# A change to a kernel

A Trainium2 kernel in raw Bass. Each change is traced through the code before it is run; then its result is given, and at the end why.

## The inputs

From the reference program:

~~~python
kernel_name = 'mk_perceiver_d1_seqx_r8_3b9205'
~~~

The reference program's inputs, by name, type and shape:

~~~text
x: float32 [32, 64, 512]
ctx_4096: float32 [32, 128, 512]
L0_xattn_Wq_d: float32 [512, 64]
L0_xattn_W_qk: float32 [64, 512]
L0_xattn_Wkv_d: float32 [512, 32]
L0_xattn_Wv_u: float32 [32, 512]
L0_attn_Wqkv: float32 [512, 384]
L0_attn_bqkv: float32 [384]
L0_attn_Wo: float32 [128, 512]
L0_attn_bo: float32 [512]
L0_ffn_weight: float32 [512, 512]
L0_ffn_hadamard: float32 [512, 512]
~~~

## The kernel

This version passes the check below. Parts that the changes do not touch are left out, as marked.

~~~python
from contextlib import ExitStack
import numpy as np
import concourse.bass as bass
from concourse import mybir
F32 = mybir.dt.float32
BF16 = mybir.dt.bfloat16
ALU = mybir.AluOpType
ACT = mybir.ActivationFunctionType
AX = mybir.AxisListType
P = 128
B, SQ, SKV, E = 32, 64, 128, 512
PAIRS = B // 2
EC = E // P
NH, LAT = 16, 32
LQ = E // 8
D2 = E // 4
# ... lines 17 to 22 stand in the diff
            return ctx.enter_context(nc.sbuf_tensor(name, shape, dt))
        def sem(name):
            return ctx.enter_context(nc.semaphore(name))
        wq_raw = sb("wq_raw", [P, EC, LQ])
        wq_c = sb("wq_c", [P, EC, LQ])
        wkv4 = sb("wkv4", [P, EC, 4, LAT])
        wqk2 = sb("wqk2", [P, E])
        wv_bd = sb("wv_bd", [P, EC, P])
        wqkv_s = sb("wqkv_s", [P, EC, 3 * D2])
        b_qkv = sb("b_qkv", [P, 3])
        wo_s = sb("wo_s", [P, E])
# ... lines 34 to 40 left out
        tern_t = sb("tern_t", [P, EC, E], BF16)
# ... lines 42 to 46 left out
        scale_row = sb("scale_row", [P, E])
        ident = sb("ident", [P, P])
        ident_b = sb("ident_b", [P, P], BF16)
        mean_w = sb("mean_w", [P, P])
        power = sb("power", [P, 1])
        score_scale = sb("score_scale", [P, 1])
        xt = sb("xt", [P, 2, EC, P])
        ct = sb("ct", [P, 2, EC, 2 * SKV])
        xr = sb("xr", [P, 2, E])
        stat1 = sb("stat1", [P, 6])
        mv1 = sb("mv1", [P, 2])
        var1 = sb("var1", [P, 1])
        rstd1 = sb("rstd1", [P, 1])
        rstd1_d = sb("rstd1_d", [P, 2])
        cq = sb("cq", [P, P])
        ckv_t = sb("ckv_t", [P, 2, SKV])
        q_t = sb("q_t", [P, 2, EC, SQ])
        ckv_n = sb("ckv_n", [P, 2, LAT + 1])
        mx = sb("mx", [P, 2, 8])
        prob = sb("prob", [P, 2, 8, SKV])
        prob_t = sb("prob_t", [P, 2, 8, P])
        rsum = sb("rsum", [P, 2, 8, 1])
        u_n = sb("u_n", [P, NH * LAT])
        u_t = sb("u_t", [P, EC, P])
        x2 = sb("x2", [P, E])
        stat2 = sb("stat2", [P, 6])
        mv2 = sb("mv2", [P, 2])
        aux2 = sb("aux2", [P, 2])
        rstd2 = sb("rstd2", [P, 1])
        x2n = sb("x2n", [P, E])
        x2b = sb("x2b", [P, E])
        x2t = sb("x2t", [P, EC, P])
        q2 = sb("q2", [P, P])
        k2 = sb("k2", [P, P])
        v2 = sb("v2", [P, P])
        mx2 = sb("mx2", [P, 1])
        s2s = sb("s2s", [P, SQ])
        p2 = sb("p2", [P, P])
        sum2 = sb("sum2", [P, 1])
        rsum2 = sb("rsum2", [P, 1])
        p2t = sb("p2t", [P, P])
        o2t = sb("o2t", [P, P])
        x3 = sb("x3", [P, 2, E])
        stat3 = sb("stat3", [P, 6])
        mv3 = sb("mv3", [P, 2])
        aux3 = sb("aux3", [P, 2])
        rstd3 = sb("rstd3", [P, 1])
        x3n = sb("x3n", [P, E])
        x3t = sb("x3t", [P, EC, P])
        amax = sb("amax", [P, 1])
        qscale = sb("qscale", [P, 1])
        qinv = sb("qinv", [P, 1])
        z = sb("z", [P, E])
        qi = sb("qi", [P, E], BF16)
        qi_t = sb("qi_t", [P, EC, P], BF16)
        prod = sb("prod", [P, E])
        res = sb("res", [P, 2, E])
        ps = ctx.enter_context(nc.psum_tensor("ps", [P, 8, 512], F32))
        W0, W1, W2, W3 = 4, 5, 6, 7
        bank0b = ps[:, W0, :].bitcast(BF16)
        qit_bank = ps[:, W3, :].bitcast(BF16)[:, 0:E]
        ld_w = {k: sem("ld_" + k) for k in ("wq", "wkv", "wqk", "wv", "wqkv", "b", "wo", "w", "had")}
        ld_xt = [sem(f"ld_xt{i}") for i in range(2)]
        ld_ct = [sem(f"ld_ct{i}") for i in range(2)]
        ld_xr = [sem(f"ld_xr{i}") for i in range(2)]
        res_free = [sem(f"res_free{i}") for i in range(2)]
# ... lines 113 to 119 left out
        made = {k: sem("made_" + k) for k in names}
        read = {k: sem("read_" + k) for k in names}
        pt_made, pt_read = sem("pt_made"), [sem("pt_read_act"), sem("pt_read_dve")]
        done = {k: sem("done_" + k) for k in (
            "stat1", "mv1", "var1", "rstd1", "rstd1d", "mx", "exp", "rsum", "stat2", "mv2", "aux2", "rstd2", "x2n",
            "x2b", "mx2", "s2s", "exp2", "rsum2", "stat3", "mv3", "aux3", "rstd3", "x3n", "amax", "qscale", "qinv", "z",
            "qi", "res")}
        def after(eng, s, pair, per=1):
            if isinstance(pair, int) and pair < 0:
                return
            eng.wait_ge(s, (pair + 1) * per)
# ... lines 131 to 141 left out
        def pt_copy(eng, copy, a, g):
            eng.wait_ge(pt_made, a * 4 + g + 1)
            after(eng, made["u"], a - 1)
            return copy(prob_t[:, g // 2, 4 * (g % 2):4 * (g % 2) + 4, :],
                        ps[:, g, :].rearrange("p (i t) -> p i t", i=4))
        block = ctx.enter_context(nc.Block())
        @block.sync
        def _(sp):
# ... lines 150 to 161 left out
            for r in range(4):
                sp.dma_start(wkv4[:, :, r, :], wkv_d.rearrange("(c p) n -> p c n", p=P)).then_inc(ld_w["wkv"], 16)
            for r in range(2):
                sp.dma_start(wqk2[64 * r:64 * r + 64, :], w_qk).then_inc(ld_w["wqk"], 16)
            load(1, 1)
            sp.wait_ge(zero_wv, 1)
            for r in range(4):
                sp.dma_start(wv_bd[32 * r:32 * r + 32, :, 32 * r:32 * r + 32],
                             wv_u.rearrange("l (c r d) -> l c r d", c=EC, r=4)[:, :, r, :]).then_inc(ld_w["wv"], 16)
            sp.dma_start(w_rows[:], weight.rearrange("(c p) n -> p c n", p=P)).then_inc(ld_w["w"], 16)
            for s in range(3):
                sp.dma_start(b_qkv[:, s:s + 1], bqkv.rearrange("(s p o) -> s p o", p=P, o=1)[s]).then_inc(ld_w["b"], 16)
            sp.dma_start(bo_row[:], bo.rearrange("(o n) -> o n", o=1).to_broadcast([P, E])).then_inc(ld_w["b"], 16)
            sp.dma_start(wo_s[:], wo).then_inc(ld_w["wo"], 16)
            sp.dma_start(wqkv_s[:], wqkv.rearrange("(c p) n -> p c n", p=P)).then_inc(ld_w["wqkv"], 16)
            sp.dma_start(had_s[:], hadamard.rearrange("(c p) n -> p c n", p=P)).then_inc(ld_w["had"], 16)
            load(2, 0)
            load(3, 1)
            with sp.Fori(2, PAIRS // 2) as j:
# ... lines 181 to 184 left out
            for p in range(PAIRS - 4, PAIRS):
                store(p, p % 2)
            for par in range(2):
                sp.wait_ge(res_free[par], 16 * (1 + PAIRS // 2))
        @block.gpsimd
        def _(pool):
            nc.gpsimd.memset(mean_w[:], 1.0 / E).then_inc(consts_set, 1)
            nc.gpsimd.memset(power[:], -0.5).then_inc(consts_set, 1)
            nc.gpsimd.memset(score_scale[:], float(LAT) ** -0.5).then_inc(consts_set, 1)
            nc.gpsimd.memset(ckv_n[:], 1.0).then_inc(consts_set, 1)
            nc.gpsimd.memset(wv_bd[:], 0.0).then_inc(zero_wv, 1)
            nc.gpsimd.memset(ident[:], 0.0).then_inc(ident_set, 1)
            nc.gpsimd.memset(ident_b[:], 0.0).then_inc(ident_set, 1)
            nc.gpsimd.memset(p2[:], 0.0).then_inc(consts_set, 1)
            pool.wait_ge(ident_set, 2)
            for m in (ident, ident_b):
                nc.gpsimd.affine_select(out=m[:], in_=m[:], compare_op=ALU.not_equal, fill=1.0, base=0,
                                        pattern=[[-1, P]], channel_multiplier=1).then_inc(ident_set, 1)
# ... lines 203 to 315 stand in the diff
            V = nc.vector
            dve.wait_ge(mean_made, 1)
            V.tensor_tensor(wq_c[:], wq_raw[:], ps[:, W0, 0:LQ].unsqueeze(1).to_broadcast([P, EC, LQ]),
                            ALU.subtract).then_inc(wq_ready, 1)
            dve.wait_ge(ld_w["w"], 16)
            V.tensor_reduce(w_abs[:], w_rows[:], AX.X, ALU.add, apply_absolute_value=True).then_inc(wabs_done, 1)
            dve.wait_ge(wabs_done, 1)
            V.tensor_scalar(w_scale[:], w_abs[:], 1.0 / E, FLOOR, ALU.mult, ALU.max).then_inc(wscale_done, 1)
            dve.wait_ge(wscale_done, 1)
            V.tensor_scalar(w_half[:], w_scale[:], 0.5, None, ALU.mult)
            V.tensor_scalar(w_nhalf[:], w_scale[:], -0.5, None, ALU.mult).then_inc(whalf_done, 1)
            V.tensor_copy(w_wide[:], w_scale[:].unsqueeze(2).to_broadcast([P, EC, P])).then_inc(wide_done, 1)
            dve.wait_ge(whalf_done, 1)
            for c in range(EC):
                if c:
                    dve.wait_ge(tern_done, c)
                V.tensor_scalar(w_neg[:], w_rows[:, c, :], w_nhalf[:, c:c + 1], None, ALU.is_lt).then_inc(neg_done, 1)
                dve.wait_ge(neg_done, c + 1)
                V.scalar_tensor_tensor(tern[:, c, :], w_rows[:, c, :], w_half[:, c:c + 1], w_neg[:], ALU.is_gt,
                                       ALU.subtract).then_inc(tern_done, 1)
            dve.wait_ge(ld_w["b"], 64)
            V.tensor_copy(bv_wide[:], b_qkv[:, 2:3].to_broadcast([P, P])).then_inc(bvw_done, 1)
            for c in range(EC):
                dve.wait_ge(ternt_made, c + 1)
                V.tensor_copy(tern_t[:, c, :], bank0b[:, 0:E] if c % 2 == 0 else ps[:, W1, :].bitcast(BF16)[:, 0:E])\
                    .then_inc(ternt_read, 1)
            dve.wait_ge(row_made, 1)
            V.tensor_copy(scale_row[:], ps[:, W2, :]).then_inc(row_read, 1)
            dve.wait_ge(cb_made, 1)
            V.tensor_tensor(const_row[:], ps[:, W3, :], bo_row[:], ALU.add).then_inc(const_ready, 1)
            def stats(src, stat, mv, aux, key, pair):
                V.bn_stats(stat[:], src).then_inc(done["stat" + key], 1)
                dve.wait_ge(ld_w["w"], 16)
                after(dve, done["stat" + key], pair)
                V.bn_aggr(mv[:], stat[:]).then_inc(done["mv" + key], 1)
                after(dve, done["mv" + key], pair)
# ... lines 352 to 441 stand in the diff
            pe.wait_ge(consts_set, 5)
            pe.wait_ge(ld_w["wq"], 16)
            for c in range(EC):
                mm = pe.matmul(ps[:, W0, 0:LQ], mean_w[:], wq_raw[:, c, :], start=(c == 0), stop=(c == EC - 1))
            mm.then_inc(mean_made, 1)
            pe.wait_ge(ident_set, 4)
            pe.wait_ge(wq_ready, 1)
            for c in range(EC):
                pe.wait_ge(tern_done, EC)
                if c >= 2:
                    pe.wait_ge(ternt_read, c - 1)
                bank = bank0b if c % 2 == 0 else ps[:, W1, :].bitcast(BF16)
                for o in range(EC):
                    mm = pe.transpose(bank[:, o * P:(o + 1) * P], tern[:, o, c * P:(c + 1) * P], ident_b[:])
                mm.then_inc(ternt_made, 1)
            pe.wait_ge(wide_done, 1)
            for o in range(EC):
                mm = pe.matmul(ps[:, W2, o * P:(o + 1) * P], w_wide[:, o, :], ident[:], start=True, stop=True)
            mm.then_inc(row_made, 1)
            pe.wait_ge(bvw_done, 1)
            pe.wait_ge(ld_w["wo"], 16)
            pe.matmul(ps[:, W3, :], bv_wide[:], wo_s[:], start=True, stop=True).then_inc(cb_made, 1)
            pe.wait_ge(ternt_read, EC)
            pe.wait_ge(row_read, 1)
# ... lines 466 to 527 stand in the diff
                        mm = pe.matmul(ps[:, r, 256 * bb + P * h:256 * bb + P * h + P],
                                       q_t[g, bb, 2 * h:2 * h + 2, :].rearrange("p c q -> p (c q)"),
# ... lines 530 to 641 stand in the diff
    import concourse.bacc as bacc
    from concourse.bass_utils import run_bass_kernel_spmd
    x = np.asarray(x)
    cx = np.asarray(ctx_4096)
    x_rows = np.ascontiguousarray(x.reshape(PAIRS, P, E))
    x_cols = np.ascontiguousarray(x.reshape(PAIRS, P, EC, P).transpose(0, 3, 2, 1))
    ctx_cols = np.ascontiguousarray(cx.reshape(PAIRS, 2 * SKV, EC, P).transpose(0, 3, 2, 1))
    named = [("x_rows", x_rows), ("x_cols", x_cols), ("ctx_cols", ctx_cols), ("wq_d", L0_xattn_Wq_d),
             ("w_qk", L0_xattn_W_qk), ("wkv_d", L0_xattn_Wkv_d), ("wv_u", L0_xattn_Wv_u), ("wqkv", L0_attn_Wqkv),
             ("bqkv", L0_attn_bqkv), ("wo", L0_attn_Wo), ("bo", L0_attn_bo), ("weight", L0_ffn_weight),
# ... lines 652 to 658 left out
    args.append(nc.dram_tensor("y", (PAIRS, P, E), F32, kind="ExternalOutput").ap())
    perceiver_kernel(nc, *args)
    r = run_bass_kernel_spmd(nc, [arrays], core_ids=[0])
    return r.results[0]["y"].reshape(B, SQ, E)
~~~

## The check

Each version is built for the chip and then run in the instruction-level simulator with its race detector on. The run must end, and the outputs must be finite and agree with the reference within bounds. A version can fail by a data race, a semaphore race, a deadlock, NaN or inf, wrong values, a read of memory that it has not written, or a refusal by the build. The simulator fills memory that was never written with NaN and refuses most reads of bytes that still belong to an earlier tile.

## Change 1, to the kernel above

~~~diff
--- before.py
+++ after.py
@@ -17,6 +17,7 @@
 EPS = 1e-5
 ROUND = 1.5 * 2.0 ** 23
 QMAX, QMIN, FLOOR = 7.0, -8.0, 1e-5
+PT_ACT, PT_DVE = (0, 1, 2), (3,)
 def perceiver_kernel(nc, x_rows, x_cols, ctx_cols, wq_d, w_qk, wkv_d, wv_u, wqkv, bqkv, wo, bo, weight, hadamard, out):
     with ExitStack() as ctx:
         def sb(name, shape, dt=F32):
@@ -203,113 +204,115 @@
             pool.wait_ge(consts_set, 5)
             for par in range(2):
                 nc.gpsimd.memset(res[:, par, 0:1], 0.0).then_inc(res_free[par], 16)
-            def body(n, k, par, A, Bp, C1, C2):
-                a, b, d = n, n - 1, n - 3
-                if A:
-                    after(pool, done["var1"], a)
-                    after(pool, done["rstd1d"], a - 1)
+            def body(n, k, par, has_n, has_n1, has_n2, has_n3):
+                n1, n2, n3 = n - 1, n - 2, n - 3
+                if has_n2:
+                    after(pool, done["aux3"], n2)
+                    after(pool, made["x3t"], n2 - 1)
+                    nc.gpsimd.tensor_tensor(rstd3[:], aux3[:, 0:1], power[:], ALU.pow).then_inc(done["rstd3"], 1)
+                    pool.wait_ge(consts_set, 5)
+                    after(pool, done["rstd3"], n2)
+                    nc.gpsimd.tensor_scalar(x3n[:], x3[:, par], aux3[:, 1:2], rstd3[:], ALU.add, ALU.mult)\
+                        .then_inc(done["x3n"], 1)
+                if has_n:
+                    after(pool, done["var1"], n)
+                    after(pool, done["rstd1d"], n - 1)
                     nc.gpsimd.tensor_tensor(rstd1[:], var1[:], power[:], ALU.pow).then_inc(done["rstd1"], 1)
-                    after(pool, done["rstd1"], a)
-                    after(pool, done["exp"], a - 1, 2)
+                    after(pool, done["rstd1"], n)
+                    after(pool, done["exp"], n - 1, 2)
                     for bb in range(2):
                         for half in range(2):
                             rows = slice(64 * bb, 64 * bb + 64)
                             last = nc.gpsimd.tensor_tensor(rstd1_d[64 * half:64 * half + 64, bb:bb + 1],
                                                            rstd1[rows, :], score_scale[rows, :], ALU.mult)
                     last.then_inc(done["rstd1d"], 1)
-                    after(pool, done["rstd1d"], a)
-                if Bp:
-                    after(pool, done["aux2"], b)
-                    after(pool, made["x2t"], b - 1)
+                    after(pool, done["rstd1d"], n)
+                if has_n3:
+                    after(pool, read["int"], n3)
+                    pool.wait_ge(res_free[1 - par], (k - 1 if par == 0 else k) * 16)
+                    nc.gpsimd.tensor_tensor(res[:, 1 - par], prod[:], x3[:, 1 - par], ALU.add).then_inc(done["res"], 1)
+                if has_n1:
+                    after(pool, done["aux2"], n1)
+                    after(pool, made["x2t"], n1 - 1)
                     nc.gpsimd.tensor_tensor(rstd2[:], aux2[:, 0:1], power[:], ALU.pow).then_inc(done["rstd2"], 1)
                     pool.wait_ge(consts_set, 5)
-                    after(pool, done["rstd2"], b)
+                    after(pool, done["rstd2"], n1)
                     nc.gpsimd.tensor_scalar(x2n[:], x2[:], aux2[:, 1:2], rstd2[:], ALU.add, ALU.mult)\
                         .then_inc(done["x2n"], 1)
-                    if isinstance(b, int) and b == 0:
+                    if isinstance(n1, int) and n1 == 0:
                         pool.wait_ge(const_ready, 1)
-                    after(pool, read["wo"], b - 1)
+                    after(pool, read["wo"], n1 - 1)
                     nc.gpsimd.tensor_tensor(x2b[:], x2[:], const_row[:], ALU.add).then_inc(done["x2b"], 1)
-                if C2:
-                    after(pool, read["int"], d)
-                    pool.wait_ge(res_free[1 - par], (k - 1 if par == 0 else k) * 16)
-                    nc.gpsimd.tensor_tensor(res[:, 1 - par], prod[:], x3[:, 1 - par], ALU.add).then_inc(done["res"], 1)
-                if Bp:
-                    after(pool, done["aux3"], b)
-                    after(pool, made["x3t"], b - 1)
-                    nc.gpsimd.tensor_tensor(rstd3[:], aux3[:, 0:1], power[:], ALU.pow).then_inc(done["rstd3"], 1)
-                    pool.wait_ge(consts_set, 5)
-                    after(pool, done["rstd3"], b)
-                    nc.gpsimd.tensor_scalar(x3n[:], x3[:, 1 - par], aux3[:, 1:2], rstd3[:], ALU.add, ALU.mult)\
-                        .then_inc(done["x3n"], 1)
             pipeline(pool, body)
         @block.scalar
         def _(act):
             def copy(dst, src):
                 return nc.scalar.activation(dst, src, ACT.Copy)
-            def exp_b(a, bb):
-                act.wait_ge(read["s"], a * 2 + 1 + bb)
+            def exp_a(n, bb):
+                act.wait_ge(read["s"], n * 2 + 1 + bb)
                 nc.scalar.activation(prob[:, bb], prob[:, bb], ACT.Exp, scale=rstd1_d[:, bb:bb + 1])\
                     .then_inc(done["exp"], 1)
-            def body(n, k, par, A, Bp, C1, C2):
-                a, b, c = n, n - 1, n - 2
-                if A:
-                    after(act, made["cq"], a)
-                    after(act, made["qt"], a - 1)
-                    copy(cq[:], ps[:, W0, 0:P]).then_inc(read["cq"], 1)
-                if Bp:
-                    after(act, made["ut"], b)
-                    after(act, made["xo"], b - 1)
-                    copy(u_t[:], ps[:, W1, :].rearrange("p (c t) -> p c t", c=EC)).then_inc(read["ut"], 1)
-                if A:
-                    after(act, made["ckvt"], a)
-                    after(act, made["s"], a - 1)
-                    copy(ckv_t[:], ps[:, W2, 0:2 * SKV].rearrange("p (b k) -> p b k", b=2)).then_inc(read["ckvt"], 1)
-                    after(act, made["qt"], a)
-                    copy(q_t[:], ps[:, W1, :].rearrange("p (c b q) -> p b c q", c=EC, b=2)).then_inc(read["qt"], 1)
-                    after(act, made["ckvn"], a)
-                    after(act, made["u"], a - 1)
+            def body(n, k, par, has_n, has_n1, has_n2, has_n3):
+                n1, n2 = n - 1, n - 2
+                if has_n:
+                    after(act, made["cq"], n)
+                    after(act, made["qt"], n - 1)
+                    copy(cq[:], ps[:, W2, 0:P]).then_inc(read["cq"], 1)
+                if has_n2:
+                    after(act, made["p2t"], n2)
+                    after(act, made["o2t"], n2 - 1)
+                    copy(p2t[:], ps[:, W1, 0:P]).then_inc(read["p2t"], 1)
+                    after(act, made["o2t"], n2)
+                    after(act, made["wo"], n2 - 1)
+                    copy(o2t[:], ps[:, W2, 0:P]).then_inc(read["o2t"], 1)
+                if has_n:
+                    after(act, made["ckvt"], n)
+                    after(act, made["s"], n - 1)
+                    copy(ckv_t[:], ps[:, W0, 0:2 * SKV].rearrange("p (b k) -> p b k", b=2)).then_inc(read["ckvt"], 1)
+                if has_n1:
+                    for g in PT_ACT:
+                        pt_copy(act, copy, n1, g).then_inc(pt_read[0], 1)
+                if has_n:
+                    after(act, made["qt"], n)
+                    copy(q_t[:], ps[:, W2, :].rearrange("p (c b q) -> p b c q", c=EC, b=2)).then_inc(read["qt"], 1)
+                    after(act, made["ckvn"], n)
+                    after(act, made["u"], n - 1)
                     copy(ckv_n[:, :, 0:LAT], ps[:, W2, 0:2 * LAT].rearrange("p (b l) -> p b l", b=2))\
                         .then_inc(read["ckvn"], 1)
-                if Bp:
-                    after(act, made["x2t"], b)
-                    after(act, made["qkv"], b - 1)
-                    copy(x2t[:], ps[:, W3, :].rearrange("p (c t) -> p c t", c=EC)).then_inc(read["x2t"], 1)
-                    after(act, made["qkv"], b)
-                    if isinstance(b, int) and b == 0:
+                if has_n1:
+                    after(act, made["ut"], n1)
+                    after(act, made["xo"], n1 - 1)
+                    copy(u_t[:], ps[:, W0, :].rearrange("p (c t) -> p c t", c=EC)).then_inc(read["ut"], 1)
+                if has_n2:
+                    after(act, made["x3t"], n2)
+                    after(act, made["had"], n2 - 1)
+                    copy(x3t[:], ps[:, W1, :].rearrange("p (c t) -> p c t", c=EC)).then_inc(read["x3t"], 1)
+                if has_n1:
+                    after(act, made["x2t"], n1)
+                    after(act, made["qkv"], n1 - 1)
+                    copy(x2t[:], ps[:, W2, :].rearrange("p (c t) -> p c t", c=EC)).then_inc(read["x2t"], 1)
+                if has_n:
+                    after(act, done["rstd1d"], n)
+                    exp_a(n, 0)
+                if has_n1:
+                    after(act, made["qkv"], n1)
+                    if isinstance(n1, int) and n1 == 0:
                         act.wait_ge(ld_w["b"], 64)
-                    after(act, made["s2"], b - 1)
-                    after(act, made["o2t"], b - 1)
+                    after(act, made["s2"], n1 - 1)
+                    after(act, made["o2t"], n1 - 1)
                     nc.scalar.activation(q2[:], ps[:, W0, 0:P], ACT.Identity, bias=b_qkv[:, 0:1])
                     nc.scalar.activation(k2[:], ps[:, W0, P:2 * P], ACT.Identity, bias=b_qkv[:, 1:2])
                     copy(v2[:], ps[:, W0, 2 * P:3 * P]).then_inc(read["qkv"], 1)
-                if C1:
-                    after(act, made["x3t"], c)
-                    after(act, made["had"], c - 1)
-                    copy(x3t[:], ps[:, W1, :].rearrange("p (c t) -> p c t", c=EC)).then_inc(read["x3t"], 1)
-                if Bp:
-                    after(act, done["s2s"], b)
-                    after(act, made["p2t"], b - 1)
-                    after(act, done["rsum2"], b - 1)
+                    after(act, done["s2s"], n1)
+                    after(act, made["p2t"], n1 - 1)
+                    after(act, done["rsum2"], n1 - 1)
                     for bb in range(2):
                         h = slice(64 * bb, 64 * bb + 64)
                         last = nc.scalar.activation(p2[h, h], s2s[h, :], ACT.Exp, scale=float(D2) ** -0.5,
                                                     accum_out=sum2[h, :])
                         last.then_inc(done["exp2"], 1)
-                    after(act, made["p2t"], b)
-                    after(act, made["o2t"], b - 1)
-                    copy(p2t[:], ps[:, W1, 0:P]).then_inc(read["p2t"], 1)
-                if A:
-                    after(act, done["rstd1d"], a)
-                    exp_b(a, 0)
-                if Bp:
-                    after(act, made["o2t"], b)
-                    after(act, made["wo"], b - 1)
-                    copy(o2t[:], ps[:, W2, 0:P]).then_inc(read["o2t"], 1)
-                if A:
-                    exp_b(a, 1)
-                    for g in range(3):
-                        pt_copy(act, copy, a, g).then_inc(pt_read[0], 1)
+                if has_n:
+                    exp_a(n, 1)
             pipeline(act, body)
         @block.vector
         def _(dve):
@@ -352,90 +355,95 @@
                 after(dve, done["x" + key + "n"], pair - 1)
                 V.tensor_scalar(aux[:, 1:2], mv[:, 0:1], -1.0, None, ALU.mult)
                 V.tensor_scalar(aux[:, 0:1], mv[:, 1:2], EPS, None, ALU.add).then_inc(done["aux" + key], 1)
-            def body(n, k, par, A, Bp, C1, C2):
-                a, b, c, d = n, n - 1, n - 2, n - 3
-                if Bp:
-                    u = ps[:, W1:W2 + 1, 0:8 * (LAT + 1)].rearrange("p b (h l) -> p b h l", h=8)
-                    after(dve, made["u"], b)
-                    V.reciprocal(rsum[:], u[:, :, :, LAT:LAT + 1]).then_inc(done["rsum"], 1)
-                    after(dve, done["rsum"], b)
-                    after(dve, made["ut"], b - 1)
-                    V.tensor_tensor(u_n[:].rearrange("p (b h l) -> p b h l", b=2, h=8), u[:, :, :, 0:LAT],
-                                    rsum[:].to_broadcast([P, 2, 8, LAT]), ALU.mult).then_inc(read["u"], 1)
-                if C2:
-                    after(dve, made["qit"], d)
-                    after(dve, made["int"], d - 1)
+            def body(n, k, par, has_n, has_n1, has_n2, has_n3):
+                n1, n2, n3 = n - 1, n - 2, n - 3
+                if has_n2:
+                    after(dve, done["exp2"], n2, 2)
+                    after(dve, read["wo"], n2 - 1)
+                    V.reciprocal(rsum2[:], sum2[:]).then_inc(done["rsum2"], 1)
+                if has_n3:
+                    after(dve, made["had"], n3)
+                    V.tensor_reduce(amax[:], ps[:, W3, :], AX.X, ALU.max, apply_absolute_value=True)\
+                        .then_inc(done["amax"], 1)
+                    after(dve, done["amax"], n3)
+                    after(dve, read["int"], n3 - 1)
+                    V.tensor_scalar(qscale[:], amax[:], FLOOR, 1.0 / QMAX, ALU.max, ALU.mult)\
+                        .then_inc(done["qscale"], 1)
+                    after(dve, done["qscale"], n3)
+                    V.reciprocal(qinv[:], qscale[:]).then_inc(done["qinv"], 1)
+                    after(dve, done["qinv"], n3)
+                    V.tensor_scalar(z[:], ps[:, W3, :], qinv[:], ROUND, ALU.mult, ALU.add).then_inc(read["had"], 1)
+                    after(dve, read["had"], n3)
+                    after(dve, made["qit"], n3 - 1)
+                    V.tensor_scalar(qi[:], z[:], ROUND, QMAX, ALU.subtract, ALU.min).then_inc(done["qi"], 1)
+                if has_n2:
+                    after(dve, made["wo"], n2)
+                    after(dve, done["rsum2"], n2)
+                    after(dve, done["x2b"], n2)
+                    after(dve, done["res"], n2 - 2)
+                    V.scalar_tensor_tensor(x3[:, par], ps[:, W1, :], rsum2[:], x2b[:], ALU.mult, ALU.add)\
+                        .then_inc(read["wo"], 1)
+                if has_n1:
+                    for g in PT_DVE:
+                        pt_copy(dve, V.tensor_copy, n1, g).then_inc(pt_read[1], 1)
+                if has_n3:
+                    after(dve, made["qit"], n3)
+                    after(dve, made["int"], n3 - 1)
                     V.tensor_scalar(qi_t[:], qit_bank.rearrange("p (c t) -> p c t", c=EC), QMIN, None, ALU.max)\
                         .then_inc(read["qit"], 1)
-                if A:
-                    after(dve, made["cq"], a)
+                if has_n2:
+                    after(dve, read["wo"], n2)
+                    stats(x3[:, par], stat3, mv3, aux3, "3", n2)
+                if has_n:
+                    after(dve, made["cq"], n)
                     dve.wait_ge(ld_xr[par], (k + 1) * 16)
                     V.bn_stats(stat1[:], xr[:, par]).then_inc(done["stat1"], 1)
                     dve.wait_ge(ld_w["wq"], 16)
-                    after(dve, done["stat1"], a)
+                    after(dve, done["stat1"], n)
                     V.bn_aggr(mv1[:], stat1[:]).then_inc(done["mv1"], 1)
-                    after(dve, done["mv1"], a)
-                    after(dve, done["rstd1"], a - 1)
+                    after(dve, done["mv1"], n)
+                    after(dve, done["rstd1"], n - 1)
                     V.tensor_scalar(var1[:], mv1[:, 1:2], EPS, None, ALU.add).then_inc(done["var1"], 1)
-                if Bp:
-                    after(dve, made["xo"], b)
-                    after(dve, done["x2b"], b - 1)
-                    V.tensor_tensor(x2[:], ps[:, W3, :], xr[:, 1 - par], ALU.add).then_inc(read["xo"], 1)
-                    after(dve, read["xo"], b)
-                    stats(x2[:], stat2, mv2, aux2, "2", b)
-                if C2:
-                    after(dve, made["int"], d)
-                    after(dve, done["res"], d - 1)
-                    V.scalar_tensor_tensor(prod[:], ps[:, W0, :], qscale[:], scale_row[:], ALU.mult, ALU.mult)\
+                if has_n1:
+                    u = ps[:, W0:W1 + 1, 0:8 * (LAT + 1)].rearrange("p b (h l) -> p b h l", h=8)
+                    after(dve, made["u"], n1)
+                    V.reciprocal(rsum[:], u[:, :, :, LAT:LAT + 1]).then_inc(done["rsum"], 1)
+                    after(dve, done["rsum"], n1)
+                    after(dve, made["ut"], n1 - 1)
+                    V.tensor_tensor(u_n[:].rearrange("p (b h l) -> p b h l", b=2, h=8), u[:, :, :, 0:LAT],
+                                    rsum[:].to_broadcast([P, 2, 8, LAT]), ALU.mult).then_inc(read["u"], 1)
+                if has_n3:
+                    after(dve, made["int"], n3)
+                    after(dve, done["res"], n3 - 1)
+                    V.scalar_tensor_tensor(prod[:], ps[:, W3, :], qscale[:], scale_row[:], ALU.mult, ALU.mult)\
                         .then_inc(read["int"], 1)
-                if Bp:
-                    after(dve, made["s2"], b)
-                    V.tensor_reduce(mx2[:], ps[:, W2, 0:SQ], AX.X, ALU.max).then_inc(done["mx2"], 1)
-                    after(dve, done["mx2"], b)
-                    after(dve, done["exp2"], b - 1, 2)
-                    V.tensor_scalar(s2s[:], ps[:, W2, 0:SQ], mx2[:], None, ALU.subtract).then_inc(done["s2s"], 1)
-                if A:
-                    after(dve, made["s"], a)
-                    for bb in range(2):
-                        s_b = ps[:, 0:4, 256 * bb:256 * bb + 256].rearrange("p r (h k) -> p r h k", h=2)
-                        V.tensor_reduce(mx[:, bb].rearrange("p (r h) -> p r h", r=4), s_b, AX.X, ALU.max)\
-                            .then_inc(done["mx"], 1)
-                        dve.wait_ge(done["mx"], a * 2 + 1 + bb)
-                        if bb == 0:
-                            after(dve, pt_made, a - 1, 4)
-                        V.tensor_tensor(prob[:, bb].rearrange("p (r h) k -> p r h k", r=4), s_b,
-                                        mx[:, bb].rearrange("p (r h o) -> p r h o", r=4, o=1)
-                                        .to_broadcast([P, 4, 2, SKV]), ALU.subtract).then_inc(read["s"], 1)
-                if Bp:
-                    after(dve, done["exp2"], b, 2)
-                    V.reciprocal(rsum2[:], sum2[:]).then_inc(done["rsum2"], 1)
-                if C1:
-                    after(dve, made["had"], c)
-                    V.tensor_reduce(amax[:], ps[:, W3, :], AX.X, ALU.max, apply_absolute_value=True)\
-                        .then_inc(done["amax"], 1)
-                    after(dve, done["amax"], c)
-                    after(dve, read["int"], d)
-                    V.tensor_scalar(qscale[:], amax[:], FLOOR, 1.0 / QMAX, ALU.max, ALU.mult)\
-                        .then_inc(done["qscale"], 1)
-                    after(dve, done["qscale"], c)
-                    V.reciprocal(qinv[:], qscale[:]).then_inc(done["qinv"], 1)
-                    after(dve, done["qinv"], c)
-                    V.tensor_scalar(z[:], ps[:, W3, :], qinv[:], ROUND, ALU.mult, ALU.add).then_inc(read["had"], 1)
-                    after(dve, read["had"], c)
-                    after(dve, made["qit"], c - 1)
-                    V.tensor_scalar(qi[:], z[:], ROUND, QMAX, ALU.subtract, ALU.min).then_inc(done["qi"], 1)
-                if Bp:
-                    after(dve, made["wo"], b)
-                    after(dve, done["rsum2"], b)
-                    after(dve, done["x2b"], b)
-                    after(dve, done["res"], b - 2)
-                    V.scalar_tensor_tensor(x3[:, 1 - par], ps[:, W0, :], rsum2[:], x2b[:], ALU.mult, ALU.add)\
-                        .then_inc(read["wo"], 1)
-                if A:
-                    pt_copy(dve, V.tensor_copy, a, 3).then_inc(pt_read[1], 1)
-                if Bp:
-                    after(dve, read["wo"], b)
-                    stats(x3[:, 1 - par], stat3, mv3, aux3, "3", b)
+                if has_n1:
+                    after(dve, made["xo"], n1)
+                    after(dve, done["x2b"], n1 - 1)
+                    V.tensor_tensor(x2[:], ps[:, W2, :], xr[:, 1 - par], ALU.add).then_inc(read["xo"], 1)
+                    after(dve, read["xo"], n1)
+                    stats(x2[:], stat2, mv2, aux2, "2", n1)
+                def less_max(bb):
+                    s_b = ps[:, 0:4, 256 * bb:256 * bb + 256].rearrange("p r (h k) -> p r h k", h=2)
+                    V.tensor_reduce(mx[:, bb].rearrange("p (r h) -> p r h", r=4), s_b, AX.X, ALU.max)\
+                        .then_inc(done["mx"], 1)
+                    if bb == 0:
+                        after(dve, pt_made, n - 1, 4)
+                    dve.wait_ge(done["mx"], n * 2 + 1 + bb)
+                    V.tensor_tensor(prob[:, bb].rearrange("p (r h) k -> p r h k", r=4), s_b,
+                                    mx[:, bb].rearrange("p (r h o) -> p r h o", r=4, o=1)
+                                    .to_broadcast([P, 4, 2, SKV]), ALU.subtract).then_inc(read["s"], 1)
+                if has_n:
+                    after(dve, made["s"], n)
+                    less_max(0)
+                if has_n1:
+                    after(dve, made["s2"], n1)
+                    V.tensor_reduce(mx2[:], ps[:, W1, 0:SQ], AX.X, ALU.max).then_inc(done["mx2"], 1)
+                    after(dve, done["mx2"], n1)
+                    after(dve, done["exp2"], n1 - 1, 2)
+                    V.tensor_scalar(s2s[:], ps[:, W1, 0:SQ], mx2[:], None, ALU.subtract).then_inc(done["s2s"], 1)
+                if has_n:
+                    less_max(1)
             pipeline(dve, body)
         @block.tensor
         def _(pe):
@@ -466,62 +474,14 @@
             pe.wait_ge(const_ready, 1)
             for key, count in (("wkv", 4), ("wqk", 2), ("wv", 4)):
                 pe.wait_ge(ld_w[key], 16 * count)
-            def body(n, k, par, A, Bp, C1, C2):
-                a, b, c, d = n, n - 1, n - 2, n - 3
-                if A:
-                    pe.wait_ge(ld_xt[par], (k + 1) * 16)
-                    after(pe, read["wo"], b - 1)
-                    for i in range(2):
-                        for t in range(2):
-                            ch = 2 * t + i
-                            mm = pe.matmul(ps[64 * t:64 * t + 64, W0, 0:P], wq_c[:, ch, :], xt[:, par, ch, :],
-                                           start=(i == 0), stop=(i == 1))
-                    mm.then_inc(made["cq"], 1)
-                if C2:
-                    after(pe, done["qi"], d)
-                    for ch in range(EC):
-                        mm = pe.transpose(qit_bank[:, ch * P:(ch + 1) * P], qi[:, ch * P:(ch + 1) * P], ident_b[:])
-                    mm.then_inc(made["qit"], 1)
-                if Bp:
-                    after(pe, read["u"], b)
-                    for ch in range(EC):
-                        mm = pe.transpose(ps[:, W1, ch * P:(ch + 1) * P], u_n[:, ch * P:(ch + 1) * P], ident[:])
-                    mm.then_inc(made["ut"], 1)
-                if A:
-                    pe.wait_ge(ld_ct[par], (k + 1) * 16)
-                    for ch in range(EC):
-                        mm = pe.matmul(ps[:, W2, 0:2 * SKV], wkv4[:, ch].rearrange("p r l -> p (r l)"),
+            def body(n, k, par, has_n, has_n1, has_n2, has_n3):
+                n1, n2, n3 = n - 1, n - 2, n - 3
+                def latents(chunks):
+                    for ch in chunks:
+                        mm = pe.matmul(ps[:, W0, 0:2 * SKV], wkv4[:, ch].rearrange("p r l -> p (r l)"),
                                        ct[:, par, ch, :], start=(ch == 0), stop=(ch == EC - 1))
-                    mm.then_inc(made["ckvt"], 1)
-                if Bp:
-                    after(pe, read["ut"], b)
-                    after(pe, read["qit"], d)
-                    for ch in range(EC):
-                        mm = pe.matmul(ps[:, W3, ch * P:(ch + 1) * P], u_t[:, ch, :], wv_bd[:, ch, :], start=True,
-                                       stop=True)
-                    mm.then_inc(made["xo"], 1)
-                if C2:
-                    after(pe, read["qit"], d)
-                    if A:
-                        after(pe, read["cq"], a)
-                    else:
-                        after(pe, read["wo"], b - 1 if Bp else PAIRS - 1)
-                    for ch in range(EC):
-                        mm = pe.matmul(ps[:, W0, :], qi_t[:, ch, :], tern_t[:, ch, :], start=(ch == 0),
-                                       stop=(ch == EC - 1))
-                    mm.then_inc(made["int"], 1)
-                if A:
-                    after(pe, read["cq"], a)
-                    after(pe, read["ut"], b)
-                    for ch in range(EC):
-                        mm = pe.matmul(ps[:, W1, ch * P:(ch + 1) * P], wqk2[:, ch * P:(ch + 1) * P], cq[:],
-                                       start=True, stop=True)
-                    mm.then_inc(made["qt"], 1)
-                    pe.wait_ge(ident_set, 4)
-                    after(pe, read["ckvt"], a)
-                    for bb in range(2):
-                        mm = pe.transpose(ps[:, W2, bb * LAT:(bb + 1) * LAT], ckv_t[0:LAT, bb, :], ident[0:LAT, 0:LAT])
-                    mm.then_inc(made["ckvn"], 1)
+                    if EC - 1 in chunks:
+                        mm.then_inc(made["ckvt"], 1)
                 def scores(bb, h):
                     for r in range(4):
                         g = slice(32 * r, 32 * r + 32)
@@ -530,112 +490,154 @@
                                        ckv_t[g, bb, :], start=True, stop=True)
                     if bb and h:
                         mm.then_inc(made["s"], 1)
-                def qkv(s):
-                    for ch in range(EC):
-                        w, xc = wqkv_s[:, ch, s * P:(s + 1) * P], x2t[:, ch, :]
-                        mm = pe.matmul(ps[:, W0, s * P:(s + 1) * P], w if s < 2 else xc, xc if s < 2 else w,
-                                       start=(ch == 0), stop=(ch == EC - 1))
-                    if s == 2:
-                        mm.then_inc(made["qkv"], 1)
-                if A:
-                    after(pe, read["qt"], a)
-                    after(pe, pt_read[0], a - 1, 3)
-                    after(pe, pt_read[1], a - 1)
-                    scores(0, 0)
-                if Bp:
-                    after(pe, done["x2n"], b)
-                    after(pe, read["xo"], b)
-                    for ch in range(EC):
-                        mm = pe.transpose(ps[:, W3, ch * P:(ch + 1) * P], x2n[:, ch * P:(ch + 1) * P], ident[:])
-                    mm.then_inc(made["x2t"], 1)
-                if A:
-                    scores(0, 1)
-                if Bp:
-                    after(pe, read["x2t"], b)
-                    if C2:
-                        after(pe, read["int"], d)
-                    elif A:
-                        after(pe, read["cq"], a)
-                    if isinstance(b, int) and b == 0:
-                        pe.wait_ge(ld_w["wqkv"], 16)
-                    qkv(0)
-                    qkv(1)
-                if A:
-                    scores(1, 0)
-                if Bp:
-                    qkv(2)
-                if A:
-                    scores(1, 1)
-                if C1:
-                    after(pe, done["x3n"], c)
-                    if A:
-                        after(pe, read["qt"], a)
-                    elif Bp:
-                        after(pe, read["ut"], b)
-                    for ch in range(EC):
-                        mm = pe.transpose(ps[:, W1, ch * P:(ch + 1) * P], x3n[:, ch * P:(ch + 1) * P], ident[:])
-                    mm.then_inc(made["x3t"], 1)
-                if Bp:
-                    after(pe, read["qkv"], b)
-                    if A:
-                        after(pe, read["ckvn"], a)
-                    for bb in range(2):
-                        h = slice(64 * bb, 64 * bb + 64)
-                        mm = pe.matmul(ps[h, W2, 0:SQ], q2[:, h], k2[:, h], start=True, stop=True)
-                    mm.then_inc(made["s2"], 1)
                 def had(ch):
                     mm = pe.matmul(ps[:, W3, :], x3t[:, ch, :], had_s[:, ch, :], start=(ch == 0), stop=(ch == EC - 1))
                     if ch == EC - 1:
                         mm.then_inc(made["had"], 1)
-                if C1:
-                    after(pe, read["x3t"], c)
-                    if Bp:
-                        after(pe, read["x2t"], b)
-                    else:
-                        after(pe, read["qit"], d)
-                    if isinstance(c, int) and c == 0:
-                        pe.wait_ge(ld_w["had"], 16)
-                    had(0)
-                    had(1)
-                if Bp:
-                    after(pe, done["exp2"], b, 2)
-                    if C1:
-                        after(pe, read["x3t"], c)
-                    elif A:
-                        after(pe, read["qt"], a)
+                def weighted(ch):
+                    for r in range(4):
+                        col = (4 * (ch % 2) + r) * (LAT + 1)
+                        for bb in range(2):
+                            mm = pe.matmul(ps[64 * bb:64 * bb + 64, W0 + ch // 2, col:col + LAT + 1],
+                                           prob_t[:, bb, 2 * r + ch // 2, 64 * (ch % 2):64 * (ch % 2) + 64],
+                                           ckv_n[:, bb, :], start=True, stop=True)
+                    if ch == EC - 1:
+                        mm.then_inc(made["u"], 1)
+                def integers(ch):
+                    mm = pe.matmul(ps[:, W3, :], qi_t[:, ch, :], tern_t[:, ch, :], start=(ch == 0), stop=(ch == EC - 1))
+                    if ch == EC - 1:
+                        mm.then_inc(made["int"], 1)
+                if has_n:
+                    pe.wait_ge(ld_xt[par], (k + 1) * 16)
+                    after(pe, read["x2t"], n2)
+                    for i in range(2):
+                        for t in range(2):
+                            ch = 2 * t + i
+                            mm = pe.matmul(ps[64 * t:64 * t + 64, W2, 0:P], wq_c[:, ch, :], xt[:, par, ch, :],
+                                           start=(i == 0), stop=(i == 1))
+                    mm.then_inc(made["cq"], 1)
+                if has_n2:
+                    after(pe, done["exp2"], n2, 2)
                     pe.transpose(ps[:, W1, 0:P], p2[:], ident[:]).then_inc(made["p2t"], 1)
-                if C1:
-                    had(2)
-                if Bp:
-                    after(pe, read["p2t"], b)
-                    after(pe, done["s2s"], b)
+                if has_n:
+                    pe.wait_ge(ld_ct[par], (k + 1) * 16)
+                    after(pe, read["qkv"], n2)
+                    latents([0, 1])
+                if has_n2:
+                    after(pe, read["p2t"], n2)
+                    if has_n:
+                        after(pe, read["cq"], n)
                     pe.matmul(ps[:, W2, 0:P], v2[:], p2t[:], start=True, stop=True).then_inc(made["o2t"], 1)
-                if C1:
-                    had(3)
-                if Bp:
-                    after(pe, read["o2t"], b)
-                    pe.matmul(ps[:, W0, :], o2t[:], wo_s[:], start=True, stop=True).then_inc(made["wo"], 1)
-                if A:
-                    after(pe, read["s"], a, 2)
+                if has_n:
+                    latents([2, 3])
+                if has_n2:
+                    after(pe, read["o2t"], n2)
+                    pe.matmul(ps[:, W1, :], o2t[:], wo_s[:], start=True, stop=True).then_inc(made["wo"], 1)
+                if has_n1:
+                    after(pe, read["s"], n1, 2)
                     for g in range(4):
                         if g % 2 == 0:
-                            pe.wait_ge(done["exp"], a * 2 + g // 2 + 1)
+                            pe.wait_ge(done["exp"], n1 * 2 + g // 2 + 1)
                         for i in range(4):
                             mm = pe.transpose(ps[:, g, i * P:(i + 1) * P], prob[:, g // 2, 4 * (g % 2) + i, :], ident[:])
                         mm.then_inc(pt_made, 1)
-                    after(pe, pt_read[0], a, 3)
-                    after(pe, pt_read[1], a)
-                    after(pe, read["ckvn"], a)
-                    after(pe, read["p2t"], b)
-                    after(pe, read["o2t"], b)
-                    for head in range(NH):
-                        ch, r = head // 4, head % 4
-                        col = (head % 8) * (LAT + 1)
-                        for bb in range(2):
-                            mm = pe.matmul(ps[64 * bb:64 * bb + 64, W1 if head < 8 else W2, col:col + LAT + 1],
-                                           prob_t[:, bb, 2 * r + ch // 2, 64 * (ch % 2):64 * (ch % 2) + 64],
-                                           ckv_n[:, bb, :], start=True, stop=True)
-                    mm.then_inc(made["u"], 1)
+                if has_n3:
+                    after(pe, done["qi"], n3)
+                    for ch in range(EC):
+                        mm = pe.transpose(qit_bank[:, ch * P:(ch + 1) * P], qi[:, ch * P:(ch + 1) * P], ident_b[:])
+                    mm.then_inc(made["qit"], 1)
+                if has_n:
+                    after(pe, read["cq"], n)
+                    after(pe, read["o2t"], n2)
+                    for ch in range(EC):
+                        mm = pe.matmul(ps[:, W2, ch * P:(ch + 1) * P], wqk2[:, ch * P:(ch + 1) * P], cq[:],
+                                       start=True, stop=True)
+                    mm.then_inc(made["qt"], 1)
+                if has_n3:
+                    after(pe, read["qit"], n3)
+                    integers(0)
+                if has_n1:
+                    after(pe, pt_read[0], n1, len(PT_ACT))
+                    after(pe, pt_read[1], n1, len(PT_DVE))
+                    after(pe, read["ckvn"], n1)
+                    if has_n:
+                        after(pe, read["ckvt"], n)
+                    after(pe, read["qkv"], n2)
+                    after(pe, read["wo"], n2)
+                for ch in range(EC):
+                    if has_n1:
+                        weighted(ch)
+                    if has_n3 and ch < EC - 1:
+                        integers(ch + 1)
+                if has_n:
+                    pe.wait_ge(ident_set, 4)
+                    after(pe, read["qt"], n)
+                    for bb in range(2):
+                        mm = pe.transpose(ps[:, W2, bb * LAT:(bb + 1) * LAT], ckv_t[0:LAT, bb, :], ident[0:LAT, 0:LAT])
+                    mm.then_inc(made["ckvn"], 1)
+                    after(pe, pt_read[0], n1, len(PT_ACT))
+                    after(pe, pt_read[1], n1, len(PT_DVE))
+                    scores(0, 0)
+                if has_n1:
+                    after(pe, read["u"], n1)
+                    for ch in range(EC):
+                        mm = pe.transpose(ps[:, W0, ch * P:(ch + 1) * P], u_n[:, ch * P:(ch + 1) * P], ident[:])
+                    mm.then_inc(made["ut"], 1)
+                if has_n2:
+                    after(pe, done["x3n"], n2)
+                    for ch in range(EC):
+                        mm = pe.transpose(ps[:, W1, ch * P:(ch + 1) * P], x3n[:, ch * P:(ch + 1) * P], ident[:])
+                    mm.then_inc(made["x3t"], 1)
+                if has_n1:
+                    after(pe, read["ut"], n1)
+                    if has_n:
+                        after(pe, read["ckvn"], n)
+                    after(pe, read["o2t"], n2)
+                    for ch in range(EC):
+                        mm = pe.matmul(ps[:, W2, ch * P:(ch + 1) * P], u_t[:, ch, :], wv_bd[:, ch, :], start=True,
+                                       stop=True)
+                    mm.then_inc(made["xo"], 1)
+                if has_n2:
+                    after(pe, read["x3t"], n2)
+                    after(pe, read["int"], n3)
+                    if isinstance(n2, int) and n2 == 0:
+                        pe.wait_ge(ld_w["had"], 16)
+                    had(0)
+                if has_n:
+                    scores(0, 1)
+                if has_n2:
+                    had(1)
+                if has_n:
+                    scores(1, 0)
+                if has_n2:
+                    had(2)
+                if has_n:
+                    scores(1, 1)
+                if has_n1:
+                    after(pe, done["x2n"], n1)
+                    after(pe, read["xo"], n1)
+                    for ch in range(EC):
+                        mm = pe.transpose(ps[:, W2, ch * P:(ch + 1) * P], x2n[:, ch * P:(ch + 1) * P], ident[:])
+                    mm.then_inc(made["x2t"], 1)
+                if has_n2:
+                    had(3)
+                if has_n1:
+                    after(pe, read["x2t"], n1)
+                    if isinstance(n1, int) and n1 == 0:
+                        pe.wait_ge(ld_w["wqkv"], 16)
+                    for s in range(3):
+                        for ch in range(EC):
+                            w, xc = wqkv_s[:, ch, s * P:(s + 1) * P], x2t[:, ch, :]
+                            mm = pe.matmul(ps[:, W0, s * P:(s + 1) * P], w if s < 2 else xc, xc if s < 2 else w,
+                                           start=(ch == 0), stop=(ch == EC - 1))
+                    mm.then_inc(made["qkv"], 1)
+                    after(pe, read["qkv"], n1)
+                    if has_n2:
+                        after(pe, read["x3t"], n2)
+                    for bb in range(2):
+                        h = slice(64 * bb, 64 * bb + 64)
+                        mm = pe.matmul(ps[h, W1, 0:SQ], q2[:, h], k2[:, h], start=True, stop=True)
+                    mm.then_inc(made["s2"], 1)
             pipeline(pe, body)
 def kernel(x, ctx_4096, L0_xattn_Wq_d, L0_xattn_W_qk, L0_xattn_Wkv_d, L0_xattn_Wv_u, L0_attn_Wqkv, L0_attn_bqkv,
            L0_attn_Wo, L0_attn_bo, L0_ffn_weight, L0_ffn_hadamard):
~~~

### Trace

1. The diff, hunk by hunk.
   - Constants `PT_ACT, PT_DVE = (0, 1, 2), (3,)` are new.
   - Pool: the order becomes x3n(n-2), rstd1(n), res(n-3), x2n and x2b(n-1). x3n reads `x3[:, par]`.
   - Scalar: the copies are reordered. cq, qt, ckvn, o2t and x2t use W2; ckvt, ut and qkv use W0; p2t and x3t use W1. Probability copies move to pair n-1.
   - Vector: quantisation moves to n-3, x3 to n-2, and the group-3 copy to n-1. u is in W0 and W1, x2 reads W2, s2 is in W1, and the integer product is in W3.
   - Tensor: the whole body is reordered with new banks and waits. `latents`, `weighted` and `integers` are interleaved.

2. Pool, pair n-2: `x3[:, par]` has the parity of n-2. Vector writes it under `after(dve, done["res"], n2 - 2)`. With n=6, pair 4 overwrites the slot of pair 2, and res(2) is on Pool in body 5. Pool had run x3n(2) earlier, in body 4, so both Pool readers are finished. `res[:, 1 - par]` for n-3 keeps its parity and its `res_free` count.

3. Probability counts: `PT_ACT` gives three increments per pair on `pt_read[0]` and `PT_DVE` one on `pt_read[1]`. The waits use `len(PT_ACT)` and `len(PT_DVE)`. For pair 0 these are 3 and 1, which agree. `prob_t` is protected by `after(eng, made["u"], a - 1)` inside `pt_copy`.

4. Can the new order deadlock in a middle body, say n=6?
   - PE cq(6) needs x2t(4), from body 5. p2t(4) needs exp2(4), and o2t(4) needs Scalar's p2t copy, its second item.
   - Transposes of pair 5 need exp(5), the last Scalar item of body 5. That needs `less_max(1)`, which follows s2s(4); s2s(4) needs s2(4), the last PE item of body 5, and s2(4) needs only the qkv copy, placed before exp2.
   - qit(3) needs qi(3), which needs had(3) from body 5. integers needs qi_t, which Vector reaches after x3(4) and the group-3 copy, both already fed by PE.
   - had(4) needs read int(3), the prod step, after u(5). Every producer precedes its wait, so no cycle shows.

5. W0 in a steady body: `latents` waits `read["qkv"]` n-2; `weighted` waits `read["ckvt"]` n and `read["qkv"]` n-2; ut waits `read["u"]`; qkv follows `read["ut"]`. Each previous reader is covered. The latents accumulation stays open across o2t, but o2t is in W2, so `start=True` there clears nothing in W0.

6. W1 in a steady body: p2t waits exp2(n-2), which follows the s2s read; wo waits `read["o2t"]`, after the p2t copy; `weighted` waits `read["wo"]`; x3t comes after `read["u"]`; s2 waits `read["x3t"]`. In the tail body 17 there is no u, but x3n(15) follows aux3 and hence read wo(15).

7. W3: qit follows qi, which follows z's read of had; integers(0) waits `read["qit"]`; had(0) waits `read["int"]` n-3. The weighted matmuls interleaved with integers are in W0 and W1, so the W3 accumulation group is undisturbed.

8. ckv_t in body 0: `read["ckvt"]` is waited on only inside `if has_n1`, so is pair 0's ckvn transpose unordered with the ckv_t copy? PE waits `after(pe, read["qt"], n)`, incremented by the q_t copy that follows the ckv_t copy on Scalar. The Trainium skill states that ScalarE's queue is strict FIFO, so the later increment covers the earlier copy.

9. W2 in a steady body, n=6: cq(6) waits `read["x2t"]` for pair 4, the last W2 tenant of body 5. Scalar's x2t copy follows its ckvn copy of pair 5, so both are covered. o2t waits `read["cq"]`, qt waits `read["o2t"]`, ckvn waits `read["qt"]`, xo waits `read["ckvn"]`, and x2t waits `read["xo"]`.

10. W2 in the first bodies. Body 0 has only `has_n`. PE issues cq(0), latents, qt(0), then `pe.transpose(ps[:, W2, bb * LAT:(bb + 1) * LAT], ...)` with `made["ckvn"]`, then the four `scores`. Scalar reads that tenant with `copy(ckv_n[:, :, 0:LAT], ps[:, W2, 0:2 * LAT]...)`, incrementing `read["ckvn"]` to 1. xo and x2t are absent, so ckvn(0), not an x2t, is the last W2 tenant of body 0.

11. Body 1 opens on PE with cq(1): `pe.wait_ge(ld_xt[par], (k + 1) * 16)`, then `after(pe, read["x2t"], n2)` with n2 = -1. `after` returns at once for a negative integer. If n were an expression instead, the wait would be for 0, which also holds nothing. The next write is `ps[64 * t:64 * t + 64, W2, 0:P]`: columns 0 to 127, all 128 partitions. Scalar's unfinished read covers columns 0 to 63 of the same bank.

12. Does some other wait order PE cq(1) after that read? In body 0, PE's last wait on Scalar is `read["qt"]` at 1, incremented before the ckvn copy. The following `after(pe, pt_read[...], n1, ...)` have n1 = -1 and return. The scores add no wait. `ld_xt[1]` belongs to `load(1, 1)`, issued among the initial weight loads, before any pair is consumed; the loader's own lines are left out, but a wait there on `read["ckvn"]` for a first load has no printed support. The first `after(pe, read["ckvn"], n1)` is in front of `weighted` in body 1, long after cq(1). Nothing therefore orders the Scalar read before the PE overwrite.

13. Time spent in sixteen scores matmuls is not ordering. The skill says PE and ScalarE touching one bank and quadrant at once is a PSUM collision, and that engines are ordered only through semaphores. From body 2 on, `read["x2t"]` of pair 0 closes the gap, so the hole is exactly at body 1.

14. Is the same hole elsewhere in the prologue? latents(1) in W0 also skips its `read["qkv"]` wait, but the W0 tenant is ckvt(0), whose copy precedes the q_t copy PE waited on. In W1, p2t is absent in body 1 and `weighted` meets only setup data, covered by `pe.wait_ge(ternt_read, EC)`. W3 is covered by `const_ready`. These are ordered.

15. Weighing: steady and tail bodies look ordered and live, and no operand changes its legality. The single finding is the unordered pair cq(1) write against ckvn(0) read in W2. It has no ordering on any schedule, so a race detector should report it early, before any value comparison. Forecast: a data race on PSUM bank 6.

Verdict before the run: it fails with a data race (chance of passing: 5 in 100).

### Result

The version failed with a data race.

~~~text
PsumBankConflict: PSUM bank conflict (core 0): PE WRITE(ps) and the earlier Activation READ(ps) both use PSUM bank 6, partitions 0-31, and nothing orders them: the earlier instruction is Activation instruction #4 and engine PE is only synchronized with Activation instructions through #3.
Prior Instruction I-373 : ACT Activation wait:S[made_ckvn]>=1 out=[dt.float32@ckv_n_set:[[66, 128], [33, 2], [1, 32]]] in=[dt.float32@ps_set+3072:[[4096, 128], [1, 64]], 0, 1, 0] func=ActivationFunctionType.Copy  update:S[read_ckvn]++1
Current Instruction I-1321 :  PE Matmult wait:S[ld_xt1]>=16 out=[dt.float32@ps_set+3072:[[4096, 64], [1, 128]]] in=[dt.float32@xt_set+512:[[1024, 128], [1, 128]], dt.float32@wq_c_set:[[256, 128], [1, 64]]] start_tensor_calc=True stop_tensor_calc=False tile_size=(128, 64) tile_position=(0, 0) 
~~~

## Trying a fix

Steps 10 to 12 found it. PE I-1321 is the first matmul of cq(1), waiting only `ld_xt1` >= 16; Activation I-373, instruction #4, is the ckvn(0) copy from bank 6. PE is synchronized through #3, the q_t copy. A repair can supply `read["ckvn"]` of pair n1 before cq.

~~~diff
--- before.py
+++ after.py
@@ -511,4 +511,5 @@
                     pe.wait_ge(ld_xt[par], (k + 1) * 16)
                     after(pe, read["x2t"], n2)
+                    after(pe, read["ckvn"], n1)
                     for i in range(2):
                         for t in range(2):
~~~

In body 1 the new wait is for `read["ckvn"]` >= 1, so cq(1) follows the Scalar read of bank 6. In body 0 it returns; later, the x2t copy already implies it. It should not deadlock: the ckvn copy of n1 needs only PE work issued in body n-1 or before. The other printed prologue tenants of W0, W1 and W3 look ordered. The remaining risk is a second fault hidden by this first one, perhaps in left-out lines. Chance of passing: 88 in 100.

The patched version passed the check.

The run confirms that the added `read["ckvn"]` wait clears the race and that this schedule ends with right values in the simulator; the patched version was not run on a chip. It cures the fault. In body 1, cq(1) gives up starting beside the Scalar copy; from body 2 on the wait adds no order, as `read["x2t"]` implies it. No part of the change is undone, and the code shows no further place to mend.

## Why change 1 failed

The deciding rule is in the PSUM page of the Trainium skill: PE and ScalarE on one bank and quadrant at once collide, even at different columns, so two such accesses must be ordered, here by a semaphore wait. Before the change cq wrote W0, and the next PE write to W2 after ckvn(0) was the head loop of u(0), behind an explicit `after(pe, read["ckvn"], a)`. A chip has no ordering in the failing version either; if the accesses overlap, the page gives an error and wrong reads (not run).

The trace in hindsight. The forecast was right for the right cause. Steps 10 to 12 decided it. One detail of step 4 is false: s2(4) does not need "only the qkv copy", since PE also waits `after(pe, read["x3t"], n2)` there, as step 6 says; PE has already passed that wait before had(0), so the conclusion on deadlock stands. Recounted: body 0 has four Activation copies before any exp (cq, ckvt, qt, ckvn), which makes the ckvn copy the fourth. Step 12 left the unseen body of `load` open; the message settles that it gave PE no ordering. The pass of the patched version settles, for the simulator, the deadlock question of step 4 and the other prologue tenants of step 14.

To carry over. When a pipelined kernel's PSUM banks are reassigned and a write is guarded by an older pair's read, run the first bodies by hand: where the guard's index is negative, find the bank's actual last reader and the wait that covers it.
